# A change to a kernel

A Trainium2 kernel in raw Bass. Each change is traced through the code before it is run; then its result is given, and at the end why.

## The kernel

This version passes the check below. Parts that the changes do not touch are left out, as marked.

~~~python
from contextlib import ExitStack
import concourse.bass as bass
from concourse import mybir
F32 = mybir.dt.float32
F32R = mybir.dt.float32r
BF16 = mybir.dt.bfloat16
F16 = mybir.dt.float16
I32 = mybir.dt.int32
U16 = mybir.dt.uint16
ALU = mybir.AluOpType
ACT = mybir.ActivationFunctionType
AX = mybir.AxisListType.X
P = 128
BANK = 512
# ... lines 15 to 22 left out
def gnn_kernel(nc, x, src, dst, W0, attn_l, attn_r, Wres, W1, a_src1, a_dst1, b1, g1, be1, Wr1, br1,
               W2, a_src2, a_dst2, b2, g2, be2, Wr2, br2, out):
    N, D = x.shape
# ... lines 26 to 30 left out
    NT = (N + P - 1) // P
    KT = D // P
    KH = HC // P
    EP = 125
    ET = E // EP
# ... lines 36 to 40 left out
    NP = len(pieces)
# ... lines 42 to 45 left out
    GT = 3
    GROUPS = (ET + GT - 1) // GT
    WIN = 32
    KEPT = GROUPS - 1
# ... lines 50 to 59 left out
    with ExitStack() as ctx:
        def sbuf(name, free, dt=F32, parts=P):
            return ctx.enter_context(nc.sbuf_tensor(name, [parts] + list(free), dt))
        def sem(name):
            return ctx.enter_context(nc.semaphore(name))
# ... lines 65 to 67 left out
        att = sbuf("att", [NT, 2 * H0])
# ... lines 69 to 81 left out
        psum = ctx.enter_context(nc.psum_tensor("psum", [P, 8, BANK], F32))
# ... lines 83 to 85 left out
        def region(name, words):
# ... lines 87 to 89 left out
            return regions.enter_context(nc.sbuf_tensor(name, [P, words], F32))
        LC2 = region("LC", NT * N)
        LC = LC2[:, 0:NT * N].rearrange("p (a b) -> p a b", a=NT)
# ... lines 93 to 95 left out
        colbuf = region("colbuf", 3 * BANK)
# ... lines 97 to 99 left out
        def overlay(stack, *places):
            made, at = [], 0
            for name, reg, start, shape in places:
                start += region_at[reg]
                assert start % 8 == 0 and start >= at
                if start > at:
                    stack.enter_context(nc.sbuf_tensor(f"{name}_before", [P, start - at], F32))
# ... lines 107 to 109 left out
                at = start + words
            return made
        banks = [psum[:, b, :] for b in range(8)]
# ... lines 113 to 129 left out
        CT = LC
# ... lines 131 to 139 left out
        HOT = 10
        edge_rows = [(0, P), (P, ET - P)]
        iota_h = edge_view([N], F16)
        PROJ, KG, XW = C0 + 2, KT // 2, 2 * P
        RHS_AT = NT * D + 4 * P
        hot_at = [RHS_AT + KT * PROJ + j * (NT * WIN // 2) for j in range(HOT // 2 + 1)]
        assert hot_at[HOT // 2] <= NT * (D + XW)
        hot_cell = [edge_view([NT * WIN], BF16, EP) for _ in range(HOT // 2)]
        hot_cell += [view(R2, at, [NT * WIN], BF16, EP) for at in hot_at[0:HOT // 2]]
        PAIR = HOT
# ... lines 150 to 152 left out
        zeros = edge_view([BANK], BF16, EP)
# ... lines 154 to 156 left out
        base_all = edge_view([GROUPS], F32, EP)
        base_i = edge_view([GROUPS + 1], I32, 1)
# ... lines 159 to 162 left out
        groups_i = edge_view([GT * EP], I32, GROUPS)
# ... lines 164 to 170 left out
        group_ends = edge_view([3], F32, GROUPS)
# ... lines 172 to 178 left out
        HG = 2 * KG
        rhs = view(R2, RHS_AT, [KT, PROJ])
        assert KG * PROJ <= BANK and 4 * P + KT * PROJ <= NT * XW
# ... lines 182 to 184 left out
        row_bufs0 += [[ring[:, at, :], ring[:, at + 1, :]] for at in range(RING0, RING, 2)]
        exp_bufs0 = [view(R3, b * NT * XW, [NT, XW]) for b in range(3)] + [view(R2, NT * D, [NT, XW])]
        assert 3 * NT * XW <= NT * D and NT * (D + XW) <= R2.shape[1] and len(row_bufs0) == SETS0
        rowsT = view(rows_flat, 0, [2, N], F32, HG)
        rowsT_late = [view(colbuf, at, [BANK], F32, HG) for at in (0, 2 * BANK)]
        late_rows = {1: NP, 4: NP + 1, 6: NP + 2}
        aggT = view(colbuf, BANK, [2, XW])
        att_part0 = view(R1, RING * N, [NT, 2 * H0])
        turn0 = [psum[:, 3 * b:3 * b + 3, :].rearrange("p a b -> p (a b)")[:, 0:NT * P].rearrange(
# ... lines 194 to 211 left out
        br1_b = [view(R1, at, [C1]) for at in br1_at]
# ... lines 213 to 222 left out
        acc1 = [psum[:, 6 + b, 0:C1] for b in range(2)]
        res1_at = [2 * N + 4 + b * HC for b in range(2)]
        res1_back = [view(R1, at, [HC]) for at in res1_at]
# ... lines 226 to 236 left out
        xl2_at += [("R1", at) for at in res1_at]
        assert len(w2_at) == len(wr2_at) == KH and len(xl2_at) == NT and 8 * w2_words <= NT * N
        assert 2 * HC + 2 * w2_words <= 2 * NT * C1 and w2_words <= colbuf.shape[1]
        w2_raw, wr2_raw = ([view(region_of[name], at + D, [D]) for name, at in places] for places in (w2_at, wr2_at))
        xl2 = [view(region_of[name], at, [D]) for name, at in xl2_at]
# ... lines 242 to 257 left out
        acc2 = [psum[:, 4 + 2 * b:6 + 2 * b, :].rearrange("p a b -> p (a b)")[:, 0:D] for b in range(2)]
        halves = [(0, BANK), (BANK, D - BANK)]
        regions.close()
        with ExitStack() as layer1:
            w1_places = sorted((at, f"w1_{part}_{b}") for b in range(WBUFS1)
                               for at, part in zip(w1_at[b], ("hi", "lo")))
            w1_tiles = overlay(layer1, *[(name, "R1", at, [KT, C1]) for at, name in w1_places],
                               ("x1T_hi", "R3", 0, [NT * KT, P]), ("x1T_lo", "R3", NT * D, [NT * KT, P]))
        w1_made = {name: tile for (at, name), tile in zip(w1_places, w1_tiles)}
# ... lines 267 to 282 left out
        places2 += [(f"xl2_lo_{i}", name, at, [1, D]) for i, (name, at) in enumerate(xl2_at)]
# ... lines 284 to 300 left out
        S.edges_in, S.w_in, S.x_in = (sem(n) for n in ("edges_in", "w_in", "x_in"))
        S.x0_in = [sem(f"x0_in_{b}") for b in range(X0)]
        S.w1_in = [sem(f"w1_in_{b}") for b in range(WBUFS1)]
        S.a1_in = [sem("a1_in_0"), sem("a1_in_1")]
        S.br1_in = [sem(f"br1_in_{b}") for b in range(2)]
        S.vecs1_in = sem("vecs1_in")
        S.x1_out = [sem(f"x1_out_{b}") for b in range(3)]
        S.res1_out = [sem(f"res1_out_{b}") for b in range(RES1)]
        S.res1_in = [sem(f"res1_in_{b}") for b in range(2)]
        S.w2_in = [sem("w2_in_early"), sem("w2_in_even"), sem("w2_in_odd")]
        S.wr2_in, S.vecs2_in, S.bias2_in, S.row2_in = (sem(n) for n in ("wr2_in", "vecs2_in", "bias2_in", "row2_in"))
        S.lc_out, S.lc_in = sem("lc_out"), [sem(f"lc_in_{b}") for b in range(3)]
        S.x1_back = [sem(f"x1_back_{b}") for b in range(2)]
        S.base_out = [sem(f"base_out_{b}") for b in range(2)]
        S.base_in = [sem(f"base_in_{b}") for b in range(BASE_TILES)]
        S.y_out = [sem(f"y_out_{b}") for b in range(4)]
        S.const, S.prep, S.edges_turned = (sem(n) for n in ("const", "prep", "edges_turned"))
        CONST_IOTA, CONST_EARLY, CONST_LOOPS = 2, 11, 13
        S.cleared, S.groups_in = sem("cleared"), sem("groups_in")
        S.win_hot, S.win_free, S.win_added = (sem(n) for n in (
            "win_hot_ready", "win_hot_free", "win_sum_added"))
        S.win_kept = sem("win_rest_kept")
        S.all_hot, S.all_free, S.all_sum, S.all_kept, S.counted = (sem(n) for n in (
            "all_hot_ready", "all_hot_free", "all_sum_ready", "all_sum_kept", "edges_counted"))
        S.w_turned, S.attnT, S.rhs_w, S.wa, S.rhs, S.x_turned, S.xT, S.ft_sum, S.ft = (sem(n) for n in (
            "w_turned", "attnT", "rhs_w", "wa", "rhs", "x_turned", "xT", "ft_sum", "ft"))
        S.diag, S.counts_turned, S.lc_ln, S.lc = (sem(n) for n in (
            "diag", "counts_turned", "lc_ln", "lc"))
        S.rows_turned, S.rowsT, S.rows_out, S.res_out, S.terms0 = (sem(n) for n in (
            "rows_turned", "rowsT", "rows_out", "res_out", "terms0"))
        S.row_in = [sem(f"row_in_{b}") for b in range(SETS0)]
        S.leaky0, S.least0, S.exp0, S.turned0, S.kept0, S.used0, S.agg0, S.agg_turned, S.agg_kept = (
            sem(n) for n in ("leaky0", "least0", "exp0", "turned0", "kept0", "used0", "agg0", "agg_turned", "agg_kept"))
        S.recip0, S.normed0, S.res_added = (sem(n) for n in ("recip0", "normed0", "res_added"))
        S.x0_added, S.bn, S.moments, S.var, S.rstd, S.x1 = (sem(n) for n in (
            "x0_added", "bn", "moments", "var", "rstd", "x1"))
        S.lc1 = sem("lc1")
        DIAG_EXP, DIAG_SHIFTED, DIAG_WHOLE, DIAG_LN = NT + 1, NT + 2, NT + 3, NT + 4
        S.x1_turned, S.x1T_hi, S.x1T_lo, S.w1_hi, S.w1_lo, S.gemm1, S.xl1, S.dots1, S.xl1_b1, S.res1 = (
            sem(n) for n in ("x1_turned", "x1T_hi", "x1T_lo", "w1_hi", "w1_lo", "gemm1", "xl1", "dots1", "xl1_b1",
                             "res1"))
        S.terms1, S.xl_hi, S.xl_lo_first, S.xl_lo = (sem(n) for n in (
            "terms1", "xl_hi", "xl_lo_first", "xl_lo"))
        S.leaky1, S.least1, S.exp1, S.turned1, S.et_hi, S.et_lo, S.used1, S.recip1, S.h_conv = (sem(n) for n in (
            "leaky1", "least1", "exp1", "turned1", "et_hi", "et_lo", "used1", "recip1", "h_conv"))
        S.h_scaled, S.h1 = (sem(n) for n in ("h_scaled", "h1"))
        S.w2_hi, S.w2_lo, S.wr2_lo, S.h1_turned, S.h1T_hi, S.h1T_lo, S.gemm2 = (sem(n) for n in (
            "w2_hi", "w2_lo", "wr2_lo", "h1_turned", "h1T_hi", "h1T_lo", "gemm2"))
        S.xl2, S.dots2, S.terms2, S.bias2, S.xl2_b2, S.x1_biased, S.base, S.xl2_hi, S.xl2_lo = (sem(n) for n in (
            "xl2", "dots2", "terms2", "bias2", "xl2_b2", "x1_biased", "base", "xl2_hi", "xl2_lo"))
        S.leaky2, S.least2, S.exp2, S.turned2, S.et2_hi, S.et2_lo, S.used2 = (
            sem(n) for n in ("leaky2", "least2", "exp2", "turned2", "et2_hi", "et2_lo",
                             "used2"))
        S.recip2, S.y_conv, S.y_centred, S.y_based, S.y = (sem(n) for n in (
            "recip2", "y_conv", "y_centred", "y_based", "y"))
        S.shift2, S.w2_lo_last = sem("shift2"), sem("w2_lo_last")
# ... lines 357 to 367 left out
        def turn_place(s, down):
            if s < 2:
                first = (0, 3) if s == 0 else (0, 6)
                return psum[:, first[down]:first[down] + (2 if first[down] == 6 else 3), :]
            first = 4 * (s % 2) + 2 * down
            return psum[:, first:first + 2, :]
        def turn_sum(s, down):
            return turn_place(s, down).rearrange("p a b -> p (a b)")
        TURNS = 2 * NT - 1
        def recips1(r):
            h, i = divmod(r, NT)
            return 12 * h + 2 * min(i // 2, HT - 1) + (2 if i == NT - 1 else 0)
        def side_bank(use):
# ... lines 381 to 388 stand in the diff
        order1 = [(b, i) for i in range(NT - 2) for b in (2, 1, 0)]
        order1 += [(0, NT - 2), (0, NT - 1), (1, NT - 2), (2, NT - 2), (1, NT - 1), (2, NT - 1)]
        order1 += [(b, i) for b in range(WBUFS1, BLOCKS1 - 2) for i in range(NT)]
        order1 += [(b, i) for i in range(NT) for b in (BLOCKS1 - 2, BLOCKS1 - 1)]
        at1 = {step: p for p, step in enumerate(order1)}
# ... lines 394 to 415 left out
        def gemm_bank1(p):
            return banks[4 + p % 4]
        def x1_psum(i):
            return psum[:, 2 * (i % 2):2 * (i % 2) + 2, :].rearrange("p a b -> p (a b)")[:, 0:D].rearrange(
                "p (k d) -> p k d", k=KT)
        def h1_psum(v):
            return psum[:, 2 * (v % 2):2 * (v % 2) + 2, :].rearrange("p a b -> p (a b)").rearrange(
# ... lines 423 to 429 left out
        def turned_ahead2(v):
            return v < 2 * NT and step_turn2[v] not in step_turn2[:v]
        def cols_of(tiles):
            at, places = 0, []
            for i in tiles:
# ... lines 435 to 442 stand in the diff
        def sync_program(e):
            e.dma_start(groups_i[0:KEPT, :], dst[0:KEPT * GT * EP].rearrange("(g e) -> g e", g=KEPT)).then_inc(S.groups_in, 16)
            e.dma_start(groups_i[KEPT:GROUPS, :], dst[E - GT * EP:E].rearrange("(g e) -> g e", g=1)).then_inc(S.groups_in, 16)
            for k, ids in enumerate((dst, src)):
                for r, (t0, n) in enumerate(edge_rows):
                    e.dma_start(edges_i[2 * k + r][0:n, :], ids[t0 * EP:(t0 + n) * EP].rearrange(
                        "(t p) -> t p", p=EP)).then_inc(S.edges_in, 16)
            for to, frm in ((W0_twice[:, 0, :], W0), (W0_twice[:, 1, :], W0), (Wres_twice[:, 0, :], Wres),
                            (Wres_twice[:, 1, :], Wres), (attn_in[0:H0, :], attn_l[0]),
                            (attn_in[H0:2 * H0, :], attn_r[0])):
                e.dma_start(to, frm).then_inc(S.w_in, 16)
# ... lines 454 to 470 left out
            def load_w1(b):
                weights, at = (W1, b) if b < H1 else (Wr1, b - H1)
                if b >= WBUFS1:
                    e.wait_ge(S.gemm1, block_done1(b - WBUFS1))
                e.dma_start(w1_raw[b % WBUFS1], weights[:, at * C1:(at + 1) * C1].rearrange(
# ... lines 476 to 496 left out
            e.wait_ge(S.rowsT, 2 * NP)
            for part in range(2):
                e.dma_start(rows_dram[part, 0:HG], rowsT[:, part, :]).then_inc(S.rows_out, 16)
# ... lines 500 to 508 left out
            for piece, (c, w) in enumerate(pieces):
                e.wait_ge(S.rowsT, 2 * (NP + piece + 1))
                for part in range(2):
                    e.dma_start(rows_dram[part, HG:H0, c:c + w], rowsT_late[part][:, 0:w]).then_inc(S.rows_out, 16)
# ... lines 513 to 549 left out
            for p in range(XLS1, BLOCKS1 * NT):
                if order1[p] == (H1 + 1, NT - 1):
                    for part in range(2):
                        e.wait_ge(S.rowsT, 4 * NP + (part + 1) * NP)
# ... lines 554 to 610 left out
            for to, frm in ((br2_b, br2), (be2_b, be2), (b2_b, b2)):
                e.dma_start(to, spread(frm)).then_inc(S.bias2_in, 16)
# ... lines 613 to 618 left out
            def load_lc(tiles, b):
                for i in tiles:
# ... lines 621 to 623 left out
            for i in range(NT):
                if i == 4:
                    e.wait_ge(S.rowsT, 8 * NP)
# ... lines 627 to 633 left out
                e.wait_ge(S.base, i + 1)
# ... lines 635 to 659 left out
            e.dma_start(out[row_slice(i), D // 2:D], y_bufs[i % 4][0:rows[i], D // 2:D]).then_inc(S.y_out[i % 4], 16)
            e.wait_ge(S.y, i + 1)
            e.dma_start(out[row_slice(i), 0:D // 2], y_bufs[i % 4][0:rows[i], 0:D // 2]).then_inc(S.y_out[i % 4], 16)
            for b in range(4):
                e.wait_ge(S.y_out[b], 16 * (len(range(b, NT, 4)) + (b == i % 4)))
# ... lines 665 to 677 stand in the diff
                last = None
                for a in range(2):
                    k = 2 * g + a
                    for (c, w), bank in zip(pieces, all_sum[a]):
                        if buf is None:
                            last = e.matmul(bank[0:rows[k], 0:w], zeros[:, 0:rows[k]], zeros[:, 0:w],
                                            start=start, stop=stop)
                        else:
                            last = e.matmul(bank[0:rows[k], 0:w], hot_part[buf][:, a * P:a * P + rows[k]],
                                            hot_full[buf][:, c:c + w], start=False, stop=False)
                return last
            e.wait_ge(S.rowsT, 2 * NP)
            e.wait_ge(S.win_kept, KEPT)
# ... lines 691 to 697 left out
                        product(buf, g, False, False).then_inc(S.all_free, 1)
                product(None, g, False, True).then_inc(S.all_sum, 1)
        W_COUNTS, FIRST_COUNTS, TURN_COUNTS, STEP = 2, 7, 22, 3
        def x_counts(turn):
            return FIRST_COUNTS + turn // 4 * STEP
        def proj_counts(pair):
            return TURN_COUNTS + pair // (2 * KG) * STEP
        assert x_counts(KT * NP - 1) < TURN_COUNTS and proj_counts(NT * KT - 1) <= GROUPS - 2
        row_turns = {NT + 1: range(NP - 1), NT + 3: range(NP - 1, NP)}
        def pe_program(e):
            e.wait_ge(S.const, CONST_EARLY)
            e.wait_ge(S.prep, PREP_EDGES_F)
            for k in range(2):
                for r, (t0, n) in enumerate(edge_rows):
                    last = e.transpose(banks[k][0:EP, t0:t0 + n], edges_f[2 * k + r][0:n, :], ident[0:n, 0:n])
            last.then_inc(S.edges_turned, 1)
            e.wait_ge(S.prep, PREP_ENDS)
            e.transpose(banks[2][0:1, 0:GROUPS], group_ends[:, 0:1], ident[0:GROUPS, 0:GROUPS])
            e.transpose(banks[2][0:1, P:P + GROUPS], group_ends[:, 2:3], ident[0:GROUPS, 0:GROUPS])
            e.transpose(banks[2][0:1, 2 * P:2 * P + GROUPS], group_ends[:, 1:2], ident[0:GROUPS, 0:GROUPS])
            e.matmul(banks[4][0:EP, 0:GROUPS], group_ends[:, 0:1].to_broadcast([GROUPS, EP]),
                     ident[0:GROUPS, 0:GROUPS], start=True, stop=True).then_inc(S.edges_turned, 1)
            e.wait_ge(S.prep, PREP_CELL)
            span = e.value_load(base_i[0:1, GROUPS:GROUPS + 1], min_val=0, max_val=N)
            e.sem_inc(S.all_free, 2)
            def count_group(g):
                with e.If(span < WIN):
# ... lines 725 to 731 stand in the diff
                    with e.Else():
                        all_pe(e)
            def count_until(done, n):
                for at in range(done, n):
                    count_group(at)
# ... lines 737 to 739 left out
            bank = side_bank(0)
            e.transpose(bank[0:C0, 0:2 * H0], attn_in, ident[0:2 * H0, 0:2 * H0])
            e.transpose(bank[:, P:P + C0], W0_twice.rearrange("p a b -> p (a b)"), ident[0:C0, 0:C0])
            e.transpose(bank[:, 2 * P:2 * P + C0], Wres_twice.rearrange("p a b -> p (a b)"),
                        ident[0:C0, 0:C0]).then_inc(S.w_turned, 1)
            done = count_until(done, 2 * W_COUNTS)
            bank = side_bank(1)
            e.wait_ge(S.attnT, 1)
            e.matmul(bank[:, 0:2 * H0], W0_twice.rearrange("p a b -> p (a b)"), attnT,
# ... lines 749 to 751 left out
            for turn in range(KT * NP):
                k, piece = divmod(turn, NP)
# ... lines 754 to 762 left out
                    last = e.transpose(x_bank(turn)[:, i * P - c:i * P - c + rows[i]],
                                       x_in[0:rows[i], i, k * P:(k + 1) * P], ident[0:rows[i], 0:rows[i]])
                last.then_inc(S.x_turned, 1)
            e.wait_ge(S.xT, KT * NP)
            def turn_rows(n):
                g, piece = divmod(n, NP)
                c, w = pieces[piece]
                if piece == 0:
                    e.wait_ge(S.ft, NT * (g + 1))
                if n >= 2:
# ... lines 773 to 779 stand in the diff
                g, i = divmod(c, NT)
                m = rows[i]
                for j in range(KG):
                    k = g * KG + j
                    done = count_until(done, proj_counts(c * KG + j))
                    if j == 0 and c >= 2:
                        e.wait_ge(S.ft, c - 1)
                    for half in range(2):
                        ps = slice(half * C0, half * C0 + C0)
                        last = e.matmul(proj_psum(c)[0:m, half, j * PROJ:(j + 1) * PROJ], xT[ps, k, i * P:i * P + m],
                                        rhs[ps, k, :], start=True, stop=True)
                last.then_inc(S.ft_sum, 1)
                for n in row_turns[c] if c in row_turns else ():
                    turn_rows(n)
            count_until(done, GROUPS)
            e.wait_ge(S.counted, 1)
            e.wait_ge(S.rowsT, 2 * NP)
            for s in range(NT):
                k = NT - 1 - s
                m = rows[k]
                def along_row():
                    for j in range(k + 1):
                        last = e.transpose(turn_sum(s, 0)[0:m, j * P:j * P + rows[j]],
                                           CT[0:rows[j], j, k * P:k * P + m], ident[0:rows[j], 0:rows[j]])
                    last.then_inc(S.counts_turned, 1)
                def along_column():
                    for j in range(k):
                        last = e.transpose(turn_sum(s, 1)[:, j * P:j * P + m], CT[0:m, k, j * P:(j + 1) * P],
# ... lines 808 to 833 left out
            def use0(n, sources):
                g = n // U
                w = sum(rows[i] for i in unit_tiles0(n))
                for s in sources:
# ... lines 838 to 842 left out
                    for k in range(2):
                        last = e.matmul(banks[6][k * C0:(k + 1) * C0, 0:w], x_in[0:m, s, (2 * g + k) * C0:(2 * g + k + 1) * C0],
# ... lines 845 to 847 left out
            def turn_agg0(n):
                b = n % 2
                e.wait_ge(S.agg0, n + 1)
                if n == 0:
                    e.wait_ge(S.rowsT, 4 * NP)
                if n >= 1:
                    e.wait_ge(S.agg_kept, n)
                for j, (at, m) in enumerate(cols_of(unit_tiles0(n))):
                    last = e.matmul(banks[7][0:m, j * P:(j + 1) * P], aggT[:, b, at:at + m], w0_diag[:, :],
# ... lines 857 to 902 left out
            def turn_exp1(r):
                n_dst = rows[r % NT]
                e.wait_ge(S.exp1, r + 1)
                if r == 0:
                    e.wait_ge(S.rowsT, 6 * NP)
# ... lines 908 to 920 left out
            for p, step in enumerate(order1):
# ... lines 922 to 926 left out
                if step == (H1 + 1, 7):
                    e.wait_ge(S.dots1, 2 * XLS1)
                    for piece, (c, w) in enumerate(pieces):
                        for i in tiles_of(piece):
                            m = rows[i]
                            last = e.transpose(banks[piece][0:H1, i * P - c:i * P - c + m], att[0:m, i, 0:H1],
# ... lines 933 to 950 left out
            def turn_h1(u):
# ... lines 952 to 958 left out
                if u >= NT + 4:
                    e.wait_ge(S.rowsT, 6 * NP + (4 if u == NT + 4 else 2 * NP))
# ... lines 961 to 963 left out
            def gemm2(v, ks):
                m = rows[step_tile2[v]]
                his, los = (w2_hi, w2_lo) if v < NT else (wr2_hi, wr2_lo)
                if ks[0] == 0:
# ... lines 968 to 972 left out
                    elif v >= NT + 2:
                        e.wait_ge(S.base, v - 1 - NT)
# ... lines 975 to 997 left out
            def use2(r):
# ... lines 999 to 1002 left out
                if r < 2:
                    e.wait_ge(S.base, NT - 1 + r)
# ... lines 1005 to 1024 left out
            def turn_row2(piece):
                c, w = pieces[piece]
                for i in tiles_of(piece):
                    m = rows[i]
                    last = e.transpose(banks[piece][0:1, i * P - c:i * P - c + m], att[0:m, i, 0:1], ident[0:m, 0:m])
# ... lines 1030 to 1059 left out
        def act_program(e):
            half = NT * N // 2
            e.preload_act_table(ACT.Ln)
            e.wait_ge(S.const, CONST_IOTA)
            e.copy(iota_h, iota_i)
            e.copy(iota_rows, iota_i[0:EP, 0:P].unsqueeze(2).to_broadcast([EP, P, PAIR])).then_inc(S.cleared, 1)
            e.copy(LC2[:, 0:half], zero.to_broadcast([P, half])).then_inc(S.cleared, 1)
            e.copy(LC2[:, half:2 * half], zero.to_broadcast([P, half])).then_inc(S.cleared, 1)
            def keep_window(g):
                if g == 0:
                    e.wait_ge(S.prep, PREP_WIDEST)
                base = e.value_load(base_i[0:1, g:g + 1], min_val=0, max_val=N - WIN)
                e.wait_ge(S.win_free, g * GT + GT)
                if g == 0:
# ... lines 1074 to 1080 stand in the diff
                return max(kept, min(counts, KEPT))
            kept = keep_until(0, W_COUNTS)
            bank = side_bank(0)
            e.wait_ge(S.w_turned, 1)
            e.copy(attnT, bank[0:C0, 0:2 * H0]).then_inc(S.attnT, 1)
            e.wait_ge(S.const, CONST_EARLY)
            for half in range(2):
                ps = slice(half * C0, half * C0 + C0)
                e.copy(w0_diag[ps, ps], bank[ps, P:P + C0])
            e.copy(rhs[:, :, 0:C0], bank[:, 2 * P:2 * P + C0].unsqueeze(1).to_broadcast([P, KT, C0])).then_inc(S.rhs_w, 1)
            kept = keep_until(kept, 2 * W_COUNTS)
            bank = side_bank(1)
            e.wait_ge(S.wa, 1)
            for half in range(2):
                ps = slice(half * C0, half * C0 + C0)
                last = e.copy(rhs[ps, :, C0:C0 + 2],
                              bank[ps, 0:2 * H0].rearrange("p (s k h) -> p k s h", s=2, h=2)[:, :, :, half])
            last.then_inc(S.rhs, 1)
            for turn in range(KT * NP):
                k, piece = divmod(turn, NP)
# ... lines 1101 to 1103 left out
                e.copy(xT[:, k, c:c + w], x_bank(turn)[:, 0:w]).then_inc(S.xT, 1)
            e.wait_ge(S.const, CONST_EARLY)
            def keep_rows(n):
                g, piece = divmod(n, NP)
                c, w = pieces[piece]
                e.wait_ge(S.rows_turned, n + 1)
                if n > NP:
# ... lines 1111 to 1117 stand in the diff
                heads = slice(HG * g, HG * (g + 1))
                sums = proj_psum(c)[0:m].rearrange("p h (k c) -> p k h c", k=KG)
                kept = keep_until(kept, proj_counts(c * KG + KG - 1))
                e.wait_ge(S.ft_sum, c + 1)
                e.copy(acc0[0:m, i, heads.start * C0:heads.stop * C0].rearrange("p (k h c) -> p k h c", h=2, c=C0),
                       sums[:, :, :, 0:C0])
                e.copy(att[0:m, i, :].rearrange("p (s h) -> p s h", s=2)[:, :, heads].rearrange(
                    "p s (k h) -> p s k h", h=2), sums[:, :, :, C0:PROJ].rearrange("p k h s -> p s k h")).then_inc(S.ft, 1)
                for n in row_turns[c] if c in row_turns else ():
                    keep_rows(n)
            keep_until(kept, GROUPS)
# ... lines 1129 to 1145 left out
            def split_w1(b):
# ... lines 1147 to 1149 left out
                e.copy(w1_hi[b % WBUFS1][:, :, :], w1_raw[b % WBUFS1]).then_inc(S.w1_hi, 1)
            def keep0(r):
# ... lines 1152 to 1156 left out
                e.copy(exp_bufs0[(2 * n + j // 2) % 4][:, :, (j % 2) * P:(j % 2) * P + rows[i]],
                       turn0[r % 2][:, :, 0:rows[i]]).then_inc(S.kept0, 1)
            def keep_agg0(n):
# ... lines 1160 to 1163 left out
                e.copy(aggT[:, n % 2, 0:w], banks[6][:, 0:w]).then_inc(S.agg0, 1)
            def keep_turned0(n):
                g, u = n // U, unit_tiles0(n)[0] // 2
                turned_ = banks[7][:, 0:XW].rearrange("p (t c) -> p t c", t=2)
                e.wait_ge(S.agg_turned, n + 1)
                for lo, hi, m in [(0, 2, P)] if rows[2 * u + 1] == P else [(0, 1, P), (1, 2, rows[2 * u + 1])]:
                    last = e.copy(acc0[0:m, 2 * u + lo:2 * u + hi, g * P:(g + 1) * P], turned_[0:m, lo:hi, :])
# ... lines 1171 to 1187 left out
            def keep_x1(i):
                m = rows[i]
                e.wait_ge(S.x1_turned, i + 1)
                e.copy(x1T_hi[:, i * KT:(i + 1) * KT, 0:m], x1_psum(i)[:, :, 0:m]).then_inc(S.x1T_hi, 1)
            def keep_xl1(p):
# ... lines 1193 to 1197 left out
                e.copy(xl1[0:m, i, h, :], gemm_bank1(p)[0:m, 0:C1]).then_inc(S.xl1, 1)
            def split_xl(h, s):
# ... lines 1200 to 1206 left out
                e.copy(xl_hi[h % 2][0:m, s, :], xl1[0:m, s, h, :]).then_inc(S.xl_hi, 1)
# ... lines 1208 to 1213 left out
            def keep_exp1(r):
# ... lines 1215 to 1218 left out
                e.copy(et_hi[r % 2][:, :, 0:w], turn1[r % 2][:, :, 0:w]).then_inc(S.et_hi, 1)
            def finish1(r):
# ... lines 1221 to 1224 left out
                e.mul(xl1[0:m, i, h, :], acc1[r % 2][0:m, :], recip[0:m, r % 8:r % 8 + 1]).then_inc(S.h_conv, 1)
            split_at2 = {2: (0,), 3: (1, 2), 4: (3,), 5: (4,), 6: (5,), 7: (6,), 8: (7,)}
            def split_w2(k):
# ... lines 1228 to 1231 left out
                e.copy(w2_hi[k], w2_raw[k]).then_inc(S.w2_hi, 1)
            def split_wr2(k):
                if k == 0:
                    e.wait_ge(S.wr2_in, 16 * KH)
                e.copy(wr2_hi[k], wr2_raw[k]).then_inc(S.w2_hi, 1)
            def keep_h1(u):
# ... lines 1238 to 1241 left out
                e.copy(h1T_hi[u % 2][:, :, 0:m], h1_psum(u)[:, :, 0:m]).then_inc(S.h1T_hi, 1)
            def keep_xl2(i):
                m = rows[i]
                e.wait_ge(S.gemm2, i + 1)
                e.copy(xl2[i][0:m, :], acc2[i % 2][0:m, :]).then_inc(S.xl2, 1)
            def keep_row2(piece):
                c, w = pieces[piece]
                e.wait_ge(S.rows_turned, 3 * NP + piece + 1)
                for part, factor in ((0, SLOPE), (1, 1.0)):
                    e.mul(rowsT2[0:1, part, c:c + w], banks[piece][0:1, 0:w], factor).then_inc(S.rowsT, 1)
            def split_xl2(i):
# ... lines 1253 to 1255 left out
                e.copy(xl2_hi[i][0:m, :], xl2[i][0:m, :]).then_inc(S.xl2_hi, 1)
# ... lines 1257 to 1262 left out
            def keep_exp2(r):
# ... lines 1264 to 1267 left out
                e.copy(et2_hi[r % 2][:, :, 0:w], turn2[:, :, 0:w]).then_inc(S.et2_hi, 1)
            def finish2(r):
# ... lines 1270 to 1277 left out
                if r == NT - 1:
                    e.mul(y_bufs[r % 4][0:m, 0:BANK], acc2[r % 2][0:m, 0:BANK],
                          recip[0:m, r % 8:r % 8 + 1]).then_inc(S.y_conv, 1)
                    e.wait_ge(S.used2, r + 2)
                    e.mul(y_bufs[r % 4][0:m, BANK:D], acc2[r % 2][0:m, BANK:D],
                          recip[0:m, r % 8:r % 8 + 1]).then_inc(S.y_conv, 1)
                    return
                e.mul(y_bufs[r % 4][0:m, :], acc2[r % 2][0:m, :], recip[0:m, r % 8:r % 8 + 1]).then_inc(S.y_conv, 1)
# ... lines 1286 to 1296 left out
            for p, step in enumerate(order1):
# ... lines 1298 to 1310 left out
                if step == (H1 + 1, 7):
                    for part, factor in ((0, SLOPE), (1, 1.0)):
                        if part:
                            e.wait_ge(S.rows_out, 9 * 16)
                        for piece, (c, w) in enumerate(pieces):
                            e.wait_ge(S.rows_turned, 2 * NP + piece + 1)
                            e.mul(rowsT1[:, c:c + w], banks[piece][0:H1, 0:w], factor).then_inc(S.rowsT, 1)
# ... lines 1318 to 1371 left out
        def bases_by_group():
            return [base_all[:, 0:KEPT].unsqueeze(2).to_broadcast([EP, KEPT, GT]),
                    base_all[:, KEPT:GROUPS].unsqueeze(2).to_broadcast([EP, 1, ET - KEPT * GT])]
        def windows_dve(e, rows_of_pair):
            def tile(t):
                if t >= HOT:
                    e.wait_ge(S.win_free, t + 1 - HOT)
                e.tensor_scalar(hot_cell[t % HOT], iota_h[0:EP, 0:NT * WIN], src_cell[:, t:t + 1], None,
                                ALU.is_equal).then_inc(S.win_hot, 1)
            def add(g, base):
                if g == 0:
                    e.wait_ge(S.cleared, 3)
                e.wait_ge(S.win_free, group_tiles(g)[-1] + 1)
                width = 1 if g < KEPT else WIN
                window_ = CT[:, :, bass.ds(base, width)]
# ... lines 1387 to 1393 stand in the diff
            for g in range(GROUPS):
                for j, t in enumerate(group_tiles(g)):
# ... lines 1396 to 1408 stand in the diff
            e.tensor_copy(src_f, src_i).then_inc(S.prep, 1)
            e.wait_ge(S.prep, PREP_CELL + 3)
            for g in range(HT):
                with e.Fori(0, ET // 2) as r:
                    for buf in range(2):
                        e.wait_ge(S.all_free, r * 2 + (g * ET + buf + 1))
                        t = r * 2 + buf
                        e.tensor_scalar(hot_full[buf], iota_h[0:EP, :], dst_f[:, bass.ds(t, 1)], None, ALU.is_equal)
                        e.tensor_scalar(hot_part[buf], iota_h[0:EP, 0:2 * P], src_f[:, bass.ds(t, 1)],
# ... lines 1418 to 1421 left out
                for a in range(2):
                    k = 2 * g + a
                    for (c, w), bank in zip(pieces, all_sum[a]):
                        last = e.tensor_copy(CT[0:rows[k], k, c:c + w], bank[0:rows[k], 0:w])
                last.then_inc(S.all_kept, 1)
                e.wait_ge(S.all_hot, (g + 1) * ET)
                e.tensor_scalar(src_f, src_f, float(-2 * P), None, ALU.add).then_inc(S.all_kept, 1)
                e.wait_ge(S.all_kept, 2 * g + 2)
        def dve_program(e):
# ... lines 1431 to 1442 left out
            e.tensor_scalar(group_ends[:, 0:1], group_ends[:, 0:1], float(N - WIN), None, ALU.min).then_inc(S.prep, 1)
# ... lines 1444 to 1447 left out
            e.tensor_copy(src_i, banks[1][0:EP, 0:ET]).then_inc(S.prep, 1)
# ... lines 1449 to 1454 left out
            e.tensor_copy(base_i[:, 0:GROUPS], banks[2][0:1, 0:GROUPS]).then_inc(S.prep, 1)
            e.wait_ge(S.prep, PREP_BASE_I)
            e.scalar_tensor_tensor(out=banks[2][0:1, P + GROUPS:P + GROUPS + KEPT - 1], in0=banks[2][0:1, 2 * P:2 * P + KEPT - 1],
                                   scalar=float(WIN - 1), in1=base_i[:, 1:KEPT], op0=ALU.add,
                                   op1=ALU.subtract).then_inc(S.prep, 1)
            e.wait_ge(S.prep, PREP_BEHIND)
            e.tensor_reduce(widest, banks[2][0:1, P:P + GROUPS + KEPT - 1], AX, ALU.max).then_inc(S.prep, 1)
            e.wait_ge(S.prep, PREP_WIDEST)
            e.tensor_copy(base_i[:, GROUPS:GROUPS + 1], widest).then_inc(S.prep, 1)
            e.tensor_copy(base_all, banks[4][0:EP, 0:GROUPS]).then_inc(S.prep, 1)
            e.wait_ge(S.prep, PREP_BASE)
            for to, node, base in zip(by_group(dst_rel), by_group(banks[0][0:EP, 0:ET]), bases_by_group()):
                e.tensor_tensor(to, node, base, ALU.subtract).then_inc(S.prep, 1)
            e.wait_ge(S.prep, PREP_REL)
            e.scalar_tensor_tensor(out=src_cell, in0=tile_i, scalar=float(WIN), in1=dst_rel, op0=ALU.mult,
                                   op1=ALU.add).then_inc(S.prep, 1)
# ... lines 1471 to 1473 left out
            span = e.value_load(base_i[0:1, GROUPS:GROUPS + 1], min_val=0, max_val=N)
            with e.If(span < WIN):
# ... lines 1476 to 1485 left out
            def leaky0(r):
# ... lines 1487 to 1494 left out
                e.scalar_tensor_tensor(out=ring[0:m, r % RING0, :], in0=row_slope[0:m, :],
                                       scalar=att_part0[0:m, i, H0 + h:H0 + h + 1], in1=row[0:m, :], op0=ALU.add,
                                       op1=ALU.max).then_inc(S.leaky0, 1)
            def least0(r):
# ... lines 1499 to 1507 left out
                e.tensor_tensor_reduce(slot, slot, LC[0:m, i, :], -1.0, MIN_CEILING, ALU.add, ALU.min,
                                       row_max[0:m, r % RING:r % RING + 1]).then_inc(S.least0, 1)
            def norm_stats(v, i, parts):
# ... lines 1511 to 1521 left out
                e.tensor_scalar(rstd[0:m, i:i + 1], moments[0:m, i, 1:2], LN_EPS, None, ALU.add).then_inc(S.var, 1)
# ... lines 1523 to 1542 left out
            def first_added(i):
# ... lines 1544 to 1548 left out
                e.tensor_tensor(tile, tile, x0[x0_slot[t]][0:m, :], ALU.add).then_inc(S.res_added, 1)
# ... lines 1550 to 1552 left out
                e.scalar_tensor_tensor(out=tile, in0=tile, scalar=0.0, in1=x0[x0_slot[t]][0:m, :], op0=ALU.max,
                                       op1=ALU.add).then_inc(S.x0_added, 1)
# ... lines 1555 to 1564 left out
            e.tensor_scalar(att_part0, att[:, :, :], SLOPE - 1.0, None, ALU.mult).then_inc(S.terms0, 1)
# ... lines 1566 to 1595 left out
            def dots1(p):
# ... lines 1597 to 1603 left out
                for k in range(2):
                    if p or k:
                        e.wait_ge(S.dots1, 2 * p + k)
                    e.tensor_tensor_reduce(junk1[0:m, :], xl1[0:m, i, h, :], a1_b[h % 3][0:m, k, :], 1.0, 0.0, ALU.mult,
                                           ALU.add, att[0:m, i, k * H1 + h:k * H1 + h + 1]).then_inc(S.dots1, 1)
            def add_br1(p):
# ... lines 1610 to 1617 left out
                e.tensor_tensor(res1[n % RES1][0:m, :], gemm_bank1(p)[0:m, 0:C1], br1_b[q % 2][0:m, :],
                                ALU.add).then_inc(S.res1, 1)
# ... lines 1620 to 1624 left out
            def leaky1(r):
# ... lines 1626 to 1636 left out
                e.scalar_tensor_tensor(out=slot1(r)[0:m, :], in0=row_slope[0:m, :],
                                       scalar=att[0:m, i, 2 * H1 + h:2 * H1 + h + 1], in1=row[0:m, :], op0=ALU.add,
                                       op1=ALU.max).then_inc(S.leaky1, 1)
            def least1(r):
# ... lines 1641 to 1645 left out
                e.tensor_tensor_reduce(slot1(r)[0:m, :], slot1(r)[0:m, :], LC[0:m, i, :], -1.0, MIN_CEILING, ALU.add,
                                       ALU.min, row_max[0:m, r % RING:r % RING + 1]).then_inc(S.least1, 1)
            def recip1(r, count):
                h, i = divmod(r, NT)
                m = rows[i + count - 1]
                to = recip[0:m, r % 8:r % 8 + count]
# ... lines 1652 to 1654 left out
                e.tensor_scalar(to, den0[0:m, i:i + count, h], 1e-16, None, ALU.add).then_inc(S.recip1, 1)
                e.wait_ge(S.recip1, recips1(r) + 1)
                e.reciprocal(to, to).then_inc(S.recip1, 1)
# ... lines 1658 to 1688 left out
            def loop_logarithm(k):
# ... lines 1690 to 1692 left out
                e.tensor_tensor_reduce(junk_loop[0:m, 0:m], LC[0:m, k, k * P:k * P + m], loop_only[0:m, 0:m], 1.0, MAX_FLOOR,
                                       ALU.add, ALU.max, diag_count[0:m, k:k + 1]).then_inc(S.diag, 1)
# ... lines 1695 to 1704 left out
            e.tensor_scalar(diag_count[:, :], diag_count[:, :], 0.5, WHOLE, ALU.mult, ALU.add).then_inc(S.diag, 1)
            e.wait_ge(S.diag, DIAG_SHIFTED)
            e.tensor_scalar(diag_count[:, :], diag_count[:, :], -WHOLE, None, ALU.add).then_inc(S.diag, 1)
            def one_more_edge(i):
# ... lines 1709 to 1712 left out
                e.scalar_tensor_tensor(out=block_, in0=loop_only[0:m, 0:m], scalar=diag_ln[0:m, i:i + 1], in1=block_,
                                       op0=ALU.add, op1=ALU.max).then_inc(S.lc1, 1)
# ... lines 1715 to 1720 left out
            for p in range(XLS1, BLOCKS1 * NT):
# ... lines 1722 to 1725 left out
                for _ in range(dots_after1[p] if p in dots_after1 else 0):
                    if scored < XLS1:
                        dots1(scored)
                        scored += 1
                        if scored == XLS1:
                            e.wait_ge(S.dots1, 2 * XLS1)
                            e.tensor_scalar(att[:, :, 2 * H1:3 * H1], att[:, :, H1:2 * H1], SLOPE - 1.0, None,
# ... lines 1733 to 1751 left out
            def h_norm(i):
# ... lines 1753 to 1761 left out
                e.scalar_tensor_tensor(out=hi, in0=hi, scalar=rstd[0:m, i:i + 1], in1=shift, op0=ALU.mult,
                                       op1=ALU.add).then_inc(S.h_scaled, 1)
                e.wait_ge(S.h_scaled, 2 * i + 2)
                e.wait_ge(S.res1_in[i % 2], 16 * (i // 2 + 1))
                e.scalar_tensor_tensor(out=hi, in0=hi, scalar=0.0, in1=res1_back[i % 2][0:m, :], op0=ALU.max, op1=ALU.add).then_inc(S.h1, 1)
# ... lines 1767 to 1779 left out
            def dots2(i):
# ... lines 1781 to 1784 left out
                for k in range(2):
                    if i or k:
                        e.wait_ge(S.dots2, 2 * i + k)
                    e.tensor_tensor_reduce(junk2[0:m, :], xl2[i][0:m, :], a2_b[k][0:m, :], 1.0, 0.0, ALU.mult,
                                           ALU.add, att[0:m, i, k:k + 1]).then_inc(S.dots2, 1)
            def add_residual2(i):
# ... lines 1791 to 1793 left out
                e.tensor_tensor(x1_back[i % 2][0:m, :], acc2[i % 2][0:m, :], x1_back[i % 2][0:m, :],
                                ALU.add).then_inc(S.base, 1)
# ... lines 1796 to 1800 left out
            def leaky2(r):
# ... lines 1802 to 1810 left out
                e.scalar_tensor_tensor(out=ring2[0:m, r % RING1, :], in0=rowbuf[0:m, 0, :], scalar=att[0:m, r, 2:3],
                                       in1=rowbuf[0:m, 1, :], op0=ALU.add, op1=ALU.max).then_inc(S.leaky2, 1)
# ... lines 1813 to 1823 left out
            def recip2(r):
                m = rows[r]
                to = recip[0:m, r % 8:r % 8 + 1]
# ... lines 1827 to 1829 left out
                e.tensor_scalar(to, den0[0:m, r, H1:H1 + 1], 1e-16, None, ALU.add).then_inc(S.recip2, 1)
                e.wait_ge(S.recip2, 2 * r + 1)
                e.reciprocal(to, to).then_inc(S.recip2, 1)
# ... lines 1833 to 1837 left out
            def last_norms(r):
# ... lines 1839 to 1850 left out
                e.scalar_tensor_tensor(out=y, in0=y, scalar=rstd[0:m, r:r + 1], in1=base_sb[r % BASE_TILES][0:m, :],
                                       op0=ALU.mult, op1=ALU.add).then_inc(S.y_based, 1)
# ... lines 1853 to 1877 left out
            for v in range(2 * NT):
# ... lines 1879 to 1897 left out
                if v == 14:
                    e.wait_ge(S.dots2, 2 * NT)
                    e.tensor_scalar(att[:, :, 2:3], att[:, :, 1:2], SLOPE - 1.0, None, ALU.mult).then_inc(S.terms2, 1)
# ... lines 1901 to 1929 left out
        def pool_program(e):
            e.memset(zero, 0.0).then_inc(S.const, 1)
            e.iota(iota_i, [[1, N]], base=0, channel_multiplier=0).then_inc(S.const, 1)
# ... lines 1933 to 1939 left out
            e.memset(att[:, :, :], 0.0).then_inc(S.const, 1)
# ... lines 1941 to 1955 left out
            def add_b1(p):
                h, i = order1[p]
                m = rows[i]
                e.tensor_tensor(xl1[0:m, i, h, :], xl1[0:m, i, h, :], b1_b[0:m, h * C1:(h + 1) * C1],
                                ALU.add).then_inc(S.xl1_b1, 1)
# ... lines 1961 to 1989 left out
            e.tensor_tensor(br2_b, br2_b, be2_b, ALU.add).then_inc(S.bias2, 1)
            e.wait_ge(S.bias2, 1)
            for i in range(NT):
                m = rows[step_tile2[NT + i]]
                e.wait_ge(S.x1_back[i % 2], 16 * (i // 2 + 1))
                e.tensor_tensor(x1_back[i % 2][0:m, :], x1_back[i % 2][0:m, :], br2_b[0:m, :],
                                ALU.add).then_inc(S.x1_biased, 1)
                m = rows[i]
                e.wait_ge(S.dots2, 2 * (i + 1))
                e.tensor_tensor(xl2[i][0:m, :], xl2[i][0:m, :], b2_b[0:m, :], ALU.add).then_inc(S.xl2_b2, 1)
# ... lines 2000 to 2037 left out
~~~

## The check

Each version is built for the chip and then run in the instruction-level simulator with its race detector on. The run must end, and the outputs must be finite and agree with the reference within bounds. A version can fail by a data race, a semaphore race, a deadlock, NaN or inf, wrong values, a read of memory that it has not written, or a refusal by the build. The simulator fills memory that was never written with NaN and refuses most reads of bytes that still belong to an earlier tile.

## Change 1, to the kernel above

~~~diff
--- before.py
+++ after.py
@@ -381,8 +381,13 @@
             return banks[3] if use % 2 else banks[7]
         def x_bank(turn):
             return (banks[7], banks[3], banks[6], banks[2])[turn % 4]
-        def row_bank(n):
-            return banks[7] if n >= NP else banks[5] if n % 2 else banks[1]
+        def row_part(n, at, w):
+            if n >= NP:
+                return banks[7][0:HG, at:at + w]
+            pair, half = (6 if n % 2 else 2), BANK // 2
+            if w > half:
+                return psum[0:HG, pair:pair + 2, half:BANK]
+            return banks[pair + at // half][0:HG, half + at % half:half + at % half + w]
         def proj_psum(c):
             return psum[:, 6:8, 0:KG * PROJ] if c % 2 else psum[:, 2:4, 0:KG * PROJ]
         ROWS1 = H1 * NT
@@ -435,8 +440,10 @@
                 places.append((at, rows[i]))
                 at += rows[i]
             return places
-        def window_psum(half):
-            return banks[4 * half][:, 0:NT * WIN].rearrange("p (i w) -> p i w", w=WIN)
+        WIN_BANKS = [banks[0], banks[4], banks[1], banks[5]]
+        AHEAD = len(WIN_BANKS)
+        def window_psum(g):
+            return WIN_BANKS[g % AHEAD][:, 0:NT * WIN].rearrange("p (i w) -> p i w", w=WIN)
         all_sum = [[banks[0], banks[1], banks[2]], [banks[4], banks[5], banks[6]]]
         PREP_EDGES_F, PREP_MAX, PREP_CLIP, PREP_ENDS = 4, 6, 7, 8
         PREP_SRC, PREP_PARTS, PREP_BASE_I, PREP_BEHIND, PREP_WIDEST, PREP_BASE, PREP_REL, PREP_CELL = 9, 11, 13, 14, 15, 17, 19, 20
@@ -665,13 +672,13 @@
         def group_tiles(g):
             return range(g * GT, min(g * GT + GT, ET))
         def windows_pe(e, g):
-            if g >= 2:
-                e.wait_ge(S.win_added, g - 1)
+            if g >= AHEAD:
+                e.wait_ge(S.win_added, g - AHEAD + 1)
             tiles = group_tiles(g)
             for t in tiles:
                 e.wait_ge(S.win_hot, t + 1)
                 hot_row = hot_rows[t // PAIR % 2][:, :, t % PAIR]
-                e.matmul(banks[4 * (g % 2)][:, 0:NT * WIN], hot_row, hot_cell[t % HOT], start=(t == tiles[0]),
+                e.matmul(WIN_BANKS[g % AHEAD][:, 0:NT * WIN], hot_row, hot_cell[t % HOT], start=(t == tiles[0]),
                          stop=(t == tiles[-1])).then_inc(S.win_free, 1)
         def all_pe(e):
             def product(buf, g, start, stop):
@@ -725,7 +732,7 @@
                     windows_pe(e, g)
                 if g == 0:
                     with e.Else():
-                        for bank in (banks[0], banks[4]):
+                        for bank in WIN_BANKS:
                             last = e.matmul(bank[:, 0:NT * WIN], zeros[:, 0:P], zeros[:, 0:NT * WIN], start=True, stop=True)
                         last.then_inc(S.win_free, ET)
                 if g == GROUPS - 1:
@@ -773,7 +780,7 @@
                     e.wait_ge(S.rowsT, 2 * (n if n >= NP else n - 1))
                 for i in tiles_of(piece):
                     m = rows[i]
-                    last = e.transpose(row_bank(n)[0:HG, i * P - c:i * P - c + m], att[0:m, i, g * HG:(g + 1) * HG],
+                    last = e.transpose(row_part(n, i * P - c, m), att[0:m, i, g * HG:(g + 1) * HG],
                                        ident[0:m, 0:m])
                 last.then_inc(S.rows_turned, 1)
             for c in range(2 * NT):
@@ -1074,7 +1081,7 @@
                     e.wait_ge(S.cleared, 3)
                 else:
                     e.wait_ge(S.win_kept, g)
-                e.copy(CT[:, :, bass.ds(base + 1, WIN - 1)], window_psum(g % 2)[:, :, 1:WIN]).then_inc(S.win_kept, 1)
+                e.copy(CT[:, :, bass.ds(base + 1, WIN - 1)], window_psum(g)[:, :, 1:WIN]).then_inc(S.win_kept, 1)
             def keep_until(kept, counts):
                 for g in range(kept, min(counts, KEPT)):
                     keep_window(g)
@@ -1111,7 +1118,9 @@
                     e.wait_ge(S.rows_out, 16 * 2 * (n - NP + 1))
                 for part, factor in ((0, SLOPE), (1, 1.0)):
                     to = rowsT_late[part][:, 0:w] if g else rowsT[:, part, c:c + w]
-                    e.mul(to, row_bank(n)[0:HG, 0:w], factor).then_inc(S.rowsT, 1)
+                    if not g and w > BANK // 2:
+                        to = to.rearrange("p (a b) -> p a b", b=BANK // 2)
+                    e.mul(to, row_part(n, 0, w), factor).then_inc(S.rowsT, 1)
             for c in range(2 * NT):
                 g, i = divmod(c, NT)
                 m = rows[i]
@@ -1387,7 +1396,7 @@
                 e.wait_ge(S.win_kept, min(g + 1, KEPT))
                 if g:
                     e.wait_ge(S.win_added, g)
-                e.tensor_tensor(window_, window_, window_psum(g % 2)[:, :, 0:width], ALU.add).then_inc(
+                e.tensor_tensor(window_, window_, window_psum(g)[:, :, 0:width], ALU.add).then_inc(
                     S.counted if g == GROUPS - 1 else S.win_added, 1)
             def base_of(g):
                 return e.value_load(base_i[0:1, g:g + 1], min_val=0, max_val=N - WIN)
@@ -1396,13 +1405,14 @@
                     if t and t % PAIR == 0:
                         rows_of_pair(t // PAIR)
                     tile(t)
-                    if g >= 2 and j == 1:
-                        add(g - 2, base)
-                    if g and j == 1:
-                        base = base_of(g - 1)
-            last_base = base_of(GROUPS - 1)
-            add(GROUPS - 2, base)
-            add(GROUPS - 1, last_base)
+                    if g >= AHEAD and j == 1:
+                        add(g - AHEAD, base)
+                    if g >= AHEAD - 1 and j == 1:
+                        base = base_of(g - AHEAD + 1)
+            for g in range(GROUPS - AHEAD, GROUPS):
+                next_base = base_of(g + 1) if g + 1 < GROUPS else None
+                add(g, base)
+                base = next_base
         def all_dve(e):
             for to, rel, base in zip(by_group(dst_f), by_group(dst_rel), bases_by_group()):
                 e.tensor_tensor(to, rel, base, ALU.add).then_inc(S.prep, 1)
~~~

### Trace

1. The hunks in order.
   - `row_bank(n)` becomes `row_part(n, at, w)`. For n < NP it uses columns 256:512 of banks 2,3 (even n) or 6,7 (odd n). For n >= NP it stays in bank 7.
   - `window_psum` now takes g over `WIN_BANKS` = banks 0, 4, 1, 5, with AHEAD = 4.
   - `windows_pe` waits `win_added >= g-3` from g = 4 and writes `WIN_BANKS[g % 4]`.
   - The Else branch zeroes four banks.
   - `turn_rows` transposes into `row_part`.
   - `keep_window` reads `window_psum(g)`.
   - `keep_rows` reads `row_part(n, 0, w)` through a reshaped `to`.
   - DVE `add` reads `window_psum(g)`.
   - The DVE driver delays the adds by four groups, with `base` read one add ahead.

2. Sizes. `halves` and `x_counts(KT*NP-1) < 22` fit D = 768, so KT = 6, KG = 3, HG = 6, PROJ = 66 and NP = 3. The left-out definitions are not all visible. NT is about 10 (`turn_place` gives s = 1 only two banks downwards). `KG * PROJ` = 198 columns, so the byte ranges 0:198 and 256:512 are disjoint. The byte layout is clean.

3. Does the window ring reuse a bank too early? Group 4 writes bank 0 after `win_added >= 1`, so add(0) is complete. Add(0) itself waited `win_kept >= 1`, so ACT's read is complete too. Group 10 writes bank 1 after `win_added >= 7`, so group 6 is added. The last group waits `win_added >= GROUPS-4`, meaning group GROUPS-5 is added. No early reuse.

4. Does the longer lag deadlock? PE at g needs add(g-4), which DVE issues after `tile(3g+1)`. That tile waits `win_free >= 3g+2-10` = 3g-8, which is group g-3 finished on PE. PE has finished g-1, so this holds. Add(g-4) waits `win_kept` g-3, and ACT gets there from `win_free` of a finished group. The loop moves.

5. Bases. At g = 3, j = 1, `base_of(0)` runs. At g = 4, add(0, base) comes first and then `base_of(1)`. At g = GROUPS-1, add(GROUPS-5) is followed by `base_of(GROUPS-4)`. The tail adds GROUPS-4 through GROUPS-1, each base read before the previous add. Every group is added once with its own base, and the last add increments `counted`.

6. Who used banks 1 and 5 before? Bank 1 held turned source ids, read by `e.tensor_copy(src_i, banks[1][0:EP, 0:ET])` before PREP_CELL, which PE waits for. Bank 5 was only the odd row bank, now moved. In the wide branch all four window banks are zeroed before ACT or DVE could use them, and `all_pe` waits `win_kept >= KEPT` and `rowsT >= 2*NP` before banks 1, 2, 5, 6. This closes.

7. Operand shapes in `keep_rows`: for w = 512, `to` becomes [6, 2, 256] and the source `psum[0:6, 2:4, 256:512]` is [6, 2, 256]. A transpose at 128 lands in bank 2, 384:512; at 256 it lands in bank 3, 256:384. Every read byte is written. A last piece of at most 256 columns reads one bank, 256 upwards, matching its transposes. Shapes agree.

8. Row transposes against projection reads. `proj_psum(c)` is banks 2,3 for even c and 6,7 for odd c. `row_turns` runs n = 0, 1 after c = NT+1 = 11 and n = 2 after c = 13. Can n = 0 meet ACT in banks 2,3? PE's last waits are `if j == 0 and c >= 2: e.wait_ge(S.ft, c - 1)`, giving ft >= 10, and in `turn_rows`, `e.wait_ge(S.ft, NT * (g + 1))`, again ft >= 10. `ft` = 10 says c = 0..9 are evacuated. The ACT copies of c = 10 raise it to 11, and they read `proj_psum(10)`, banks 2,3, partitions 0:m. PE writes banks 2,3, partitions 0:6, without waiting for them.

9. Does a counting wait order them? proj_counts(30..35) is 22 + 5*3 = 37 for both c = 10 and c = 11, so c = 11 adds no window group. ACT for c = 10 first keeps up to group 36, then waits `ft_sum >= 11`, then copies. Nothing PE waits on follows those copies. Not ordered.

10. n = 1 goes to banks 6,7. For it `piece == 0` and `n >= 2` are both false, so it has no wait at all. PE issues it straight after the c = 11 `ft_sum` increment and the n = 0 transposes. The same `ft_sum` = 12 releases ACT's two copies of `proj_psum(11)` out of banks 6,7. PE write and ACT read of the same banks and quadrant 0 are unordered. In the old code n = 0, 1 went to banks 1 and 5, which the projections never used.

11. The reverse direction: c = 12 writes banks 2,3 after `ft >= 11`. ACT reaches `keep_rows(0)`, reading banks 2,3, after its c = 11 copies. The c = 12 matmuls have no wait on `rowsT`, so they can overlap `keep_rows(0)`. c = 13 waits `ft >= 12`, and ft 12 precedes `keep_rows`, so banks 6,7 meet `keep_rows(1)` likewise.

12. Do the disjoint columns excuse this? The Trainium skill's PSUM page says a TensorE write and a ScalarE read in the same bank and 32-partition quadrant at one time raise `PSUM_COLLISION`, disjoint columns included, and that guarding must be by bank and quadrant, not by address. Different partitions do not help here, since rows 0:6 lie in quadrant 0 and the projection covers it too. The accumulate bits do no harm, as each projection matmul is a complete `start=True, stop=True` group.

13. Weighing. The ring, the bases, the wide branch and the shapes hold. The row transposes share banks 2,3 and 6,7 with unfinished ACT reads, with no semaphore between them, and the n = 1 case lies right in the overlap window. Values would be right byte by byte, so the forecast failure is a PSUM bank conflict reported as a race. The remaining doubt is whether the detector compares banks or only bytes.

Verdict before the run: it fails with a data race (chance of passing: 17 in 100).

### Result

The version failed with a data race.

~~~text
PsumBankConflict: PSUM bank conflict (core 0): Activation READ(psum) and the earlier PE WRITE(psum) both use PSUM bank 2, partitions 0-31, and nothing orders them: the earlier instruction is PE instruction #257 and engine Activation is only synchronized with PE instructions through #249.
Prior Instruction I-1108 :  PE Matmult out=[dt.float32@psum_set+1408:[[4096, 6], [1, 128]]] in=[dt.float32@ident_set:[[128, 128], [1, 128]], dt.float32@att_set+24:[[240, 128], [1, 6]]] start_tensor_calc=True stop_tensor_calc=True is_transpose=True tile_size=(128, 32) tile_position=(0, 0) 
Current Instruction I-10337 : ACT TensorCopy wait:S[ft_sum]>=11 out=[dt.float32@R3_set+8064:[[15360, 128], [1, 384]]] in=[dt.float32@psum_set+1024:[[4096, 128], [66, 3], [512, 2], [1, 64]]] 
~~~

## Trying a fix

Step 8 found this fault: the PE write at `psum_set+1408` is the n = 0, i = 1 transpose at bank 2, column 384, while the Activation read waiting `ft_sum` >= 11 evacuates c = 10 and is ordered only through PE #249. Steps 10 and 11 name the sibling races, also mended here.

~~~diff
--- before.py
+++ after.py
@@ -775,5 +775,7 @@
                 g, piece = divmod(n, NP)
                 c, w = pieces[piece]
-                if piece == 0:
+                if n < NP:
+                    e.wait_ge(S.ft, NT + 1 + n)
+                elif piece == 0:
                     e.wait_ge(S.ft, NT * (g + 1))
                 if n >= 2:
@@ -792,4 +794,6 @@
                     if j == 0 and c >= 2:
                         e.wait_ge(S.ft, c - 1)
+                    if j == 0 and NT + 2 <= c < NT + 2 + NP:
+                        e.wait_ge(S.rowsT, 2 * (c - NT - 1))
                     for half in range(2):
                         ps = slice(half * C0, half * C0 + C0)
~~~

Row turns 0, 1, 2 now wait `ft` 11, 12, 13, so the copies of c = 10, 11, 12 are done; projections 12, 13, 14 wait `rowsT` 2, 4, 6, so the row reads are done. Deadlock is the new risk, but ACT needs only windows below 37, then 40, which PE has already issued at each wait. The four-bank ring's tail has not been reached yet, so a hidden fault there is the main doubt. Chance of passing: 87 in 100.

The patched version passed the check.

The pass confirms that the added waits leave no conflict or deadlock in the check and that the ring's tail ends rightly; the patched version was not run on a chip. It cures the fault and keeps the four-bank ring and `row_part`. It gives up the overlap of row turns 0 to 2 with ACT's copies of c = 10 to 12, and that of projections 12 to 14 with ACT's reads of the turned rows. Steps 10 and 11 omit n = 2 and c = 14, also mended. No run tested either edit alone.

## Why change 1 failed

The message states the deciding rule, and the Trainium skill's PSUM page agrees: a TensorE write and a ScalarE read on one bank and quadrant collide even in disjoint columns, and colliding readers mostly get wrong data. A chip is harmed whenever the two overlap in time. Before the change the early rows were protected by sitting in banks 1 and 5, which `proj_psum` does not use.

The trace in hindsight. The forecast before the first run was right, and step 8 decided it with the exact pair.

Step 4 is false in "3g-8, which is group g-3 finished on PE": 3g-8 counts only the first tile of group g-3, which finishes at 3g-6. Step 5's "each base read before the previous add" fails for GROUPS-4, whose base is read after add(GROUPS-5). Step 6's "Bank 5 was only the odd row bank" is false: `all_sum` also holds `banks[5]`. None changes the outcome.

Step 2 inferred NT from the printed `turn_place`, as the value of N is not printed; the message's `att` row of 240 words, at 24 words a tile, gives 10. The ranges 0:198 and 256:512 that step 2 calls byte ranges are fp32 columns. Step 13's doubt is settled: the check works by bank. The races of steps 10 and 11 were not reported by a run of their own; the patched version orders both by waits on `ft` and `rowsT`.

To carry over. When a change moves a PSUM tile into the free columns of another stage's bank, check that every access by another engine to that bank and quadrant is ordered by a semaphore, in both directions; disjoint columns do not help.
